# A change to a kernel

A Trainium2 kernel in raw Bass. Each change is traced through the code before it is run; then its result is given, and at the end why.

## The inputs

From the reference program:

~~~python
kernel_name = 'mk_seq_postln_d2_jaxref_r8_17a64d'
~~~

The reference program's inputs, by name, type and shape:

~~~text
L0_attn_x: float32 [8, 512, 128]
L0_attn_Wk: float32 [128, 128]
L0_attn_Wq: float32 [128, 128]
L0_attn_Wv: float32 [128, 128]
L0_attn_Wo: float32 [128, 128]
L0_attn_bo: float32 [128]
L0_attn_kln_g: float32 [8]
L0_attn_kln_b: float32 [8]
L0_attn_qln_g: float32 [8]
L0_attn_qln_b: float32 [8]
L0_ffn_gamma_x: float32 [128]
L0_ffn_gamma_slot: float32 [128]
L0_ffn_slot_embeds: float32 [8, 64, 128]
L0_ffn_w1: float32 [128, 512]
L0_ffn_w2: float32 [512, 128]
L1_attn_Wq: float32 [128, 128]
L1_attn_Wk: float32 [128, 128]
L1_attn_Wv: float32 [128, 128]
L1_attn_Wb: float32 [128, 16]
L1_attn_Wo: float32 [128, 128]
L1_attn_ln1: float32 [128]
L1_attn_ln2: float32 [128]
L1_attn_Wg: float32 [128, 512]
L1_attn_Wu: float32 [128, 512]
L1_attn_Wd: float32 [512, 128]
L1_ffn_w1_w: float32 [512, 128]
L1_ffn_w1_s: float32 [512]
L1_ffn_w2_w: float32 [512, 128]
L1_ffn_w2_s: float32 [512]
L1_ffn_h1_w: float32 [512, 512]
L1_ffn_h1_s: float32 [512]
L1_ffn_h2_w: float32 [512, 512]
L1_ffn_h2_s: float32 [512]
L1_ffn_w3_w: float32 [128, 512]
L1_ffn_w3_s: float32 [128]
~~~

## The kernel

This version passes the check below. Parts that the changes do not touch are left out, as marked.

~~~python
from contextlib import ExitStack
import numpy as np
import concourse.bass as bass
from concourse import mybir
F32 = mybir.dt.float32
F32R = mybir.dt.float32r
BF16 = mybir.dt.bfloat16
I32 = mybir.dt.int32
ALU = mybir.AluOpType
ACT = mybir.ActivationFunctionType
X = mybir.AxisListType.X
P = 128
B, S, D = 8, 512, 128
NT = S // P
NH, HD = 16, 8
NG = NH // 4
NE, NS = 8, 64
N = NE * NS
# ... lines 19 to 26 left out
QUARTER = NC // 4
X_LATE = 19
# ... lines 29 to 33 left out
LN_EPS = 1e-5
# ... lines 35 to 37 left out
RSQRT_SCALE = 64.0 / 9
CREDIT = 1
class Handoff:
# ... lines 41 to 52 left out
    def filled(self, use, i):
        return i * len(self.order) + self.order.index(use) + 1
    def emptied(self, use, i):
        return i * self.total[self.engine[use]] + self.ordinal[use]
# ... lines 57 to 65 left out
class Ring:
# ... lines 67 to 72 left out
    def wait_free(self, pe, use, now, before):
        k = [u for _, u in self.seq].index(use)
        for part, index in ((self.seq[:k], now), (self.seq, before)):
            for h, u in reversed(part):
                if h in index and self.place[u] == self.place[use]:
                    pe.wait_ge(h.taken[h.engine[u]], CREDIT + h.emptied(u, index[h]))
                    return
class Order:
    def __init__(self, eng, done, per, i, first):
        self.eng, self.sem, self.base, self.n, self.first, self.per = eng, done, i * per, 0, first, per
        self.between = None
    def mark(self, ins):
        ins.then_inc(self.sem, 1)
        self.n += 1
    def settle(self):
        self.eng.wait_ge(self.sem, self.first + self.base + self.n)
    def complete(self):
        if self.between:
            self.between()
        self.settle()
    def step(self, ins):
        self.mark(ins)
        self.complete()
    def end(self, name):
        assert self.n == self.per, (name, self.n, self.per)
def build(nc, A, out, taps=None):
    ctx = ExitStack()
    with ctx:
        def sb(name, shape, dt=F32):
            return ctx.enter_context(nc.sbuf_tensor(name, shape, dt))
        def sem(name):
            return ctx.enter_context(nc.semaphore(name))
        ps = ctx.enter_context(nc.psum_tensor("ps", [P, 8, 512], F32))
        q_rep = nc.dram_tensor("q_rep", (NH, 4, HD, S), F32, kind="Internal").ap()
        k_rep = nc.dram_tensor("k_rep", (NH, 4, HD, S), F32, kind="Internal").ap()
        proj_d = nc.dram_tensor("proj_d", (B, 3, N2, P, TS), F32, kind="Internal").ap()
# ... lines 109 to 115 stand in the diff
        mask_qk = sb("mask_qk", [P, P], BF16)
        w_qkv = sb("w_qkv", [P, 3 * D])
        w_out = sb("w_out", [P, D])
        bias_o = sb("bias_o", [P, D])
        qk_gb = sb("qk_gb", [P, 4])
        slot_T = sb("slot_T", [P, N])
        gamma_x = sb("gamma_x", [P, 1])
        gamma_s = sb("gamma_s", [P, 1])
# ... lines 124 to 126 left out
        w_mix = sb("w_mix", [P, QW])
        w_o1 = sb("w_o1", [P, D])
        ln12 = sb("ln12", [P, 2])
        late = sb("late", [P, 14 * HID])
# ... lines 131 to 136 stand in the diff
        kr = sb("kr", [P, NG, S], F32R)
        hilo = sb("hilo", [P, 2, 2, S], F32R)
        class Carve:
            def __init__(self, at=0, of=arena):
                self.at, self.of = at, of
            def take(self, *shape):
                n = int(np.prod(shape))
                ap = self.of[:, self.at:self.at + n]
                self.at += n
                assert self.at <= self.of.shape[1], self.at
                if len(shape) == 2:
                    return ap.rearrange("p (a b) -> p a b", a=shape[0])
                if len(shape) == 3:
                    return ap.rearrange("p (a b c) -> p a b c", a=shape[0], b=shape[1])
                if len(shape) == 4:
                    return ap.rearrange("p (a b c d) -> p a b c d", a=shape[0], b=shape[1], c=shape[2])
                assert len(shape) == 1
                return ap
# ... lines 155 to 194 left out
        xT = c1.take(S)
        act_T = c1.take(S)
        qk = c1.take(NT, 2 * D)
        qk_var = c1.take(P)
        qk_r = c1.take(P)
        qk_t = c1.take(P)
        v_new = c1.take(NT, D)
# ... lines 202 to 204 left out
        prob_at = c1.at
# ... lines 206 to 226 left out
        qk_sq = c1.take(NT, 2 * D)
        qk_n = qk_sq
        heads_sq = qk_sq.rearrange("p t (w d) -> p (t w) d", d=HD)
        qk_T = c1.take(2, S)
        y_sq = c1.take(NT, D)
        y_moe = c1.take(NT, D)
        x1T = c1.take(S)
        x2T = c1.take(S)
        st_e = c1.take(8, NT)
        done_e = c1.take(4, D)
        proj = c1.take(3, S)
        beta_s = c1.take(S)[0:NH, :]
# ... lines 239 to 245 stand in the diff
        slot_n = c0.take(4)
# ... lines 247 to 252 stand in the diff
        x2t = [c2.take(4, D) for _ in range(2)]
        bn2 = c2.take(4, 6)
        bn4 = c2.take(4, 6)
        o_c = c2.take(HD, TS)
        assert c2.at <= prob_at
# ... lines 258 to 285 left out
        w_s = [c2.take(QUARTER * HD, CH, HD + 1) for _ in range(2)]
        k_u = [c2.take(QUARTER * HD, HD, CH + 1) for _ in range(2)]
        live = [tile[:, :, :, CH].rearrange("p (c v) d -> p c v d", v=HD) for tile in k_u]
        v_neg = [tile[:, :, :, HD].rearrange("p (c v) j -> p c v j", v=HD) for tile in w_s]
        st_both = slot_T[:, 256:256 + 64].rearrange("p (k a b) -> p k a b", k=2, a=8)
# ... lines 291 to 298 stand in the diff
        w_taken = sem("w_taken")
        w_final = sem("w_final")
# ... lines 301 to 303 left out
        x_loaded, xT_loaded = sem("x_loaded"), sem("xT_loaded")
        x_biased = sem("x_biased")
        f_ready, f_act, f_dve = sem("f_ready"), sem("f_act"), sem("f_dve")
# ... lines 307 to 311 left out
        qk_squared, qk_normed = sem("qk_squared"), sem("qk_normed")
        split_done, split_stored = sem("split_done"), [sem("q_split_stored"), sem("k_split_stored")]
        rep_loaded = [sem("rep_loaded_low"), sem("rep_loaded_high")]
        max_placed = [sem("max_placed_low"), sem("max_placed_high")]
        k_ready, k_dve = sem("k_ready"), sem("k_dve")
        s_ready, s_taken = sem("s_ready"), sem("s_taken")
        p_arrived, p_causal = sem("p_arrived"), sem("p_causal")
        p_ready, p_taken = sem("p_ready"), sem("p_taken")
# ... lines 320 to 325 left out
        v_placed, front_done = sem("v_placed"), sem("front_done")
# ... lines 327 to 347 left out
        setup_pool = sem("setup_pool")
        counted = [g_ready, g_act, tail_done, scan_done, w_placed, v_negated, f_ready, f_act, f_dve, pv_ready, pv_act, v_placed, front_done, x_loaded, xT_loaded, x_biased, t_ready, t_act, t_dve, n_ready, n_act, n_dve, moe_done, rec_done, qk_squared, qk_normed, split_done, *split_stored, *rep_loaded, *max_placed, k_ready, k_dve, s_ready, s_taken, p_ready, p_taken, p_causal, x1_ready, xr_ready, top_ready, inv_ready, x2_ready, proj_stored, x2_stored, m_ready, m_act, m_dve, pairs_made, l_squared, l_kb, norms_done, x2_added, h_done, a1_ready, a1_act, a1_dve, a2_ready, a2_act, a2_dve, gated1, gated2, qk_made, qkd_done, om_made, om_summed, ln3_done, ln4_done, hn_done, x3_ready, x4_ready, stored, dve_done, *sc_loaded, pre_loaded, pre_stored, wy_done, *x2_loaded, h_added, h_squared, o_stored, o_loaded, hist_kept, x1_done]
        F = Handoff(f_ready, {"act": f_act, "dve": f_dve}, [],
# ... lines 351 to 356 left out
        T = Handoff(t_ready, {"act": t_act, "dve": t_dve}, [],
# ... lines 358 to 391 left out
        NX = len(x_units)
        p_units = [(g, jt, pr) for g in range(NG) for jt in range(NT) for pr in range(2)]
# ... lines 394 to 445 left out
            return (p_mix_late, p_beta_late) if beside_last(b) else (p_mix, p_beta)
        def held(b):
# ... lines 448 to 453 stand in the diff
            return [(p.pairs[:, :, r * (r - 1) // 2:r * (r - 1) // 2 + r, :], kc[:, :, 0:r, :],
                     wc[:, :, r, 0:HD].unsqueeze(2).broadcast_to([P, NC, r, HD])) for r in range(1, CH)]
# ... lines 456 to 462 left out
        def _(sp):
            def load(dst, src, loaded=w_loaded, **kw):
                sp.dma_start(dst, src, **kw).then_inc(loaded, 16)
            def load_xT(b):
                sp.dma_start(xT, A["x_T"][b, :, :]).then_inc(xT_loaded, 16)
            def load_x(b, first=False):
                if not first:
                    sp.wait_ge(f_ready, CREDIT + F.filled(f"qkv{NT - 1}", b - 1))
                    load_xT(b)
                    sp.wait_ge(x_biased, CREDIT + b)
# ... lines 473 to 490 stand in the diff
            load(w_mix[:, 3 * D:], A["L1_attn_Wb"])
            load(ln12[:, 0:1], col("L1_attn_ln1"))
            load(ln12[:, 1:2], col("L1_attn_ln2"))
            load(e_w1, A["L0_ffn_w1"])
            load(e_w2, A["L0_ffn_w2"].rearrange("(c p) d -> p c d", p=P))
# ... lines 496 to 498 left out
            sp.wait_ge(setup_pool, 4)
# ... lines 500 to 502 left out
            def replicate(b):
                def store_part(j, c, part):
                    sp.dma_start((q_rep, k_rep)[j][:, c, :, :], hilo[:, j, part, :].bitcast(F32)).then_inc(split_stored[j], 16)
                sp.wait_ge(f_dve, CREDIT + F.emptied("qT", b))
                store_part(0, 0, 0)
                store_part(0, 1, 0)
# ... lines 509 to 523 stand in the diff
                        .then_inc(rep_loaded[half], 16)
            def place_maxima(b, h):
                sp.wait_ge((f_dve, k_dve)[h], CREDIT + (F.emptied("nm0", b), K.emptied("nm1", b))[h])
                for g in range(2 * h, 2 * h + 2):
                    rows = slice(4 * NT * (g % 2), 4 * NT * (g % 2) + 4 * NT)
                    sp.dma_start(qr[24:P:32, g, :].bitcast(F32), nm_T[h][rows, :]).then_inc(max_placed[h], 16)
# ... lines 530 to 542 left out
            def load_heads(b):
# ... lines 544 to 548 left out
                else:
                    sp.wait_ge(p_ready, CREDIT + B * len(p_units))
# ... lines 551 to 560 left out
            def turn(b, kept, tail, x):
# ... lines 562 to 569 left out
                    store_x2(tail)
                place_maxima(b + 1, 0)
                if x is not None:
# ... lines 573 to 581 stand in the diff
            turn(1, None, None, 3)
            turn(2, None, 0, 4)
            turn(3, None, 1, 5)
# ... lines 585 to 628 left out
            def step(t, mlp, done, h):
                if mlp is not None:
                    turn_o(mlp, mlp == 0)
                if 2 <= t + 1 < N2:
                    load_tile(t + 1, 1 - h)
                if done is not None:
                    store_x4(done)
                if mlp is not None and t + 1 < N2:
                    sp.wait_ge(a1_dve, CREDIT + A1.emptied("fo", mlp))
                    load_x2(t + 1, 1 - h)
            sp.wait_ge(pre_stored, CREDIT + (B - 3) * 16)
            sp.wait_ge(last_stored, 16)
            for t in range(2):
                sp.dma_start(sc[t][0:P - 2 * NH, :], scan_d[t, 0:B - 2, :, :].rearrange("b h w -> (b h) w")).then_inc(sc_loaded[t], 16)
            store_x2(B - 1)
            def keep(b, cols, loaded):
                for t in range(2):
                    sp.dma_start(sc[t][b * NH:(b + 1) * NH, cols], heads_of(b).out[t * NH:(t + 1) * NH, cols]).then_inc(loaded[t], 16)
# ... lines 647 to 673 left out
            sp.wait_ge(half_applied, 2)
            sp.dma_start(out_rows[0, :, bass.ds((N2 - 1) * TS, TS), :].rearrange("j t d -> t j d"), x4[0:TS, :, :]) \
                .then_inc(stored, 16)
# ... lines 677 to 682 stand in the diff
            g.memset(ones_zeros[:, 1, :], 1.0).then_inc(setup_pool, 1)
            g.wait_ge(setup_pool, 4)
            g.affine_select(out=ident[:, :], in_=ident[:, :], compare_op=ALU.not_equal, fill=1.0,
                            base=0, pattern=[[-1, P]], channel_multiplier=1).then_inc(setup_pool, 1)
            g.affine_select(out=mask_qk[:, :], in_=mask_qk[:, :], compare_op=ALU.is_ge, fill=MASK,
# ... lines 688 to 695 stand in the diff
                g.wait_ge(qk_normed, CREDIT + b)
                g.tensor_tensor(qk_sq, qk, qk, ALU.mult).then_inc(qk_squared, 1)
            def low_part(b, j):
                g.wait_ge(f_dve, CREDIT + F.emptied(("qT", "kT")[j], b))
                g.tensor_tensor(hilo[:, j, 1, :], qk_T[:, j, :], hilo[:, j, 0, :].bitcast(F32), ALU.subtract) \
                    .then_inc(split_done, 1)
            def place_v(b):
                g.wait_ge(pv_ready, CREDIT + b * len(V.order))
                g.tensor_tensor(v_aug[:, :, :, 0:HD], v_new.rearrange("p t (h d) -> p t h d", d=HD),
                                v_aug[:, :, :, HD:HD + 1].broadcast_to([P, NT, NH, HD]), ALU.mult).then_inc(v_placed, 1)
# ... lines 706 to 711 left out
            def causal(b, gg, jt):
                g.wait_ge(p_taken, CREDIT + b * len(p_units) + gg * PU + 2 * jt + 2)
                g.sem_inc(p_arrived, 1)
# ... lines 715 to 717 left out
            def squares_heads(b, front):
                mix, _ = mix_of(b)
# ... lines 720 to 723 left out
                if front is not None:
                    g.wait_ge(f_ready, CREDIT + F.filled("kT", front))
# ... lines 726 to 749 left out
            def add_combined(b):
                g.wait_ge(t_act, CREDIT + T.emptied("mo", b))
                g.wait_ge(x1_ready, CREDIT + b + 1)
                g.tensor_tensor(y_moe, y_moe, x1, ALU.add).then_inc(moe_done, 1)
# ... lines 754 to 778 left out
            def last_slot():
                for gg in range(NG):
                    for jt in range(NT):
                        causal(B - 1, gg, jt)
                        if (gg, jt) == (0, 1):
                            squares_heads(B - 4, None)
# ... lines 785 to 793 stand in the diff
            slot(1, 0, 2, None)
            slot(2, 1, 3, None)
            with g.Fori(0, B - 4) as i:
                slot(i + 3, i + 2, i + 4, i)
            last_slot()
            def out_products(t, h, q, x3_first):
                cs = slice(q * QUARTER, (q + 1) * QUARTER)
                half, hs = q // 2, slice(q % 2 * QUARTER, (q % 2 + 1) * QUARTER)
# ... lines 802 to 823 left out
            def normalise_h(t, h):
                g.wait_ge(h_done, CREDIT + (t + 1) * DVE_H)
                g.tensor_tensor(hn, h1, st_h[:, 3, :].unsqueeze(2).broadcast_to([P, 4, D]), ALU.mult).then_inc(hn_done, 1)
                g.tensor_tensor(x2t[h], x2t[h], h1, ALU.add).then_inc(x2_added, 1)
            def step(scan, mlp, last, h, ahead=None, gated=0, x3_at=3):
                if last is not None:
                    for c in range(gated, HC):
                        gate_ab(last, c)
                if ahead is not None:
                    out_products(scan, h, 0, False)
                if mlp is not None:
                    normalise_h(mlp, 1 - h)
                    for c in range(HC):
                        gate_gu(mlp, c)
                if scan is not None:
                    if ahead is None:
                        out_products(scan, h, 0, False)
                    out_products(scan, h, 1, x3_at == 1)
                    out_products(scan, h, 2, ahead is not None)
                    if ahead is not None:
                        gate_ab(ahead, 0)
                        gate_ab(ahead, 1)
                    out_products(scan, h, 3, True)
# ... lines 847 to 857 left out
        def _(pe):
            def turn_weights(bank, srcs):
                for k, src in enumerate(srcs):
                    last = pe.transpose(ps[:, bank, k * P:(k + 1) * P], src, ident[:, :])
                return last
            def turn_mlp_weights():
                pe.wait_ge(raw_loaded, 4 * 16)
                for j, job in enumerate(s_jobs):
# ... lines 866 to 871 left out
                    turn_weights(j % 4, job).then_inc(w_ready, 1)
                pe.wait_ge(w_taken, len(s_jobs))
            def fill(use, turn):
                ring.wait_free(pe, use, *turn)
                return ps[:, ring.bank(use), :]
            def transposes(use, turn, srcs):
                bank = fill(use, turn)
                for k, src in enumerate(srcs):
# ... lines 880 to 886 stand in the diff
                if j == 0:
                    pe.wait_ge(qk_normed, CREDIT + b + 1)
                transposes(("qT", "kT")[j], turn, [qk_n[:, t, j * D:(j + 1) * D] for t in range(NT)]).then_inc(f_ready, 1)
# ... lines 890 to 896 stand in the diff
                if use in beside:
                    ring.wait_free(pe, use, *turn)
# ... lines 899 to 912 left out
            def idle_matmuls(n, bank=6):
                for _ in range(n):
                    pe.matmul(ps[:, bank, :], ident_b[:, :], mask_qk[:, :].unsqueeze(1).broadcast_to([P, 4, P]),
                              start=True, stop=True)
            def transpose_maxima(b, turn, h):
                pe.wait_ge(s_taken, CREDIT + b * NX + (h + 1) * (NX // 2))
                transposes(f"nm{h}", turn, [neg_max[:, 8 * h:8 * h + 8, :].rearrange("p h t -> p (h t)")]) \
                    .then_inc((f_ready, k_ready)[h], 1)
            def scores(b, gg, jt, turn):
                for k in range(gg * PU + 2 * jt, gg * PU + 2 * jt + 2):
                    if k == PU + 3:
                        idle_matmuls(2, ring.bank("nm1"))
                    _, _, pr = p_units[k]
# ... lines 926 to 931 left out
                    last.then_inc(p_ready, 1)
            def products(b, gg, jt):
# ... lines 934 to 937 left out
                pe.wait_ge(p_causal, CREDIT + b * NG * NT + gg * NT + jt + 1)
# ... lines 939 to 1021 left out
            def slot(b, moe, front, tail, before, last=False):
# ... lines 1023 to 1174 left out
                filled = moe is not None
                for end, piece in zip(UNITS_TO, pieces):
# ... lines 1177 to 1185 left out
                    elif filled and front is not None:
                        idle_matmuls(2)
                maxima_to(X_LATE)
                if front is not None and not filled:
# ... lines 1190 to 1214 stand in the diff
            now = slot(2, 1, 3, 0, now)
            with pe.Fori(0, B - 4) as i:
                slot(i + 3, i + 2, i + 4, i + 1, {N1: i + 2, K: i + 2, XE: i + 2, AS: i + 2, T: i + 1, F: i + 3, XL: i + 3, G: i})
            turn = slot(B - 1, B - 2, None, B - 3,
                        {N1: B - 2, K: B - 2, XE: B - 2, AS: B - 2, T: B - 3, F: B - 1, XL: B - 1, G: B - 4}, True)
# ... lines 1220 to 1227 left out
            def late_slot_logits(c):
                pe.matmul(late_bank(f"M{c}"), slot_T[:, c * P:(c + 1) * P], x1T, start=True, stop=True).then_inc(m_ready, 1)
            def late_token_logits(t):
                pe.matmul(late_bank(f"L{t}"), x1T[:, t * P:(t + 1) * P], slot_T[:, :], start=True, stop=True).then_inc(m_ready, 1)
# ... lines 1232 to 1254 left out
            pe.wait_ge(p_taken, CREDIT + B * len(p_units))
# ... lines 1256 to 1475 left out
        def _(act):
# ... lines 1477 to 1483 left out
            def take(R, use, b, dst, src, func=ACT.Copy, **kw):
                act.wait_ge(R.ready, CREDIT + R.filled(use, 0 if R is TL else b))
                bank = bank_of(R, use, b)
                return act.activation(dst, src(ps[:, bank, :]), func, **kw)
            def take_qkv(b, t):
                if t == 0:
                    act.wait_ge(qk_normed, CREDIT + b)
                    act.wait_ge(v_placed, CREDIT + b)
                take(F, f"qkv{t}", b, qk[:, t, :], lambda p: p[:, 0:2 * D])
                act.activation(v_new[:, t, :], ps[:, ring.bank(f"qkv{t}"), 2 * D:3 * D], ACT.Copy).then_inc(f_act, 1)
# ... lines 1494 to 1511 left out
            def take_logits(b, n, t):
                j, dst = {"L": (0, comb), "M": (1, disp_T)}[n]
                R, _ = moe_of(b)
# ... lines 1515 to 1517 left out
            def take_combine(b, t):
                R, _ = moe_of(b)
                take(R, f"cT{t}", b, comb_T[:, :, t * P:(t + 1) * P],
                     lambda p: p.rearrange("p (c s) -> p c s", c=4)).then_inc(R.taken["act"], 1)
            def take_gathered(b):
                R, _ = moe_of(b)
                act.wait_ge(inv_ready, CREDIT + b + 1)
                for c in range(4):
                    r = take(R, "sn", b, slots_n[:, c, :], lambda p: p[:, c * P:(c + 1) * P], ACT.Identity,
                             scale=z_inv[:, 1, c:c + 1])
                r.then_inc(R.taken["act"], 1)
            def take_slots(b):
                R, _ = moe_of(b)
                take(R, "slots", b, slots, lambda p: p, ACT.Identity, scale=gamma_x[:, 0:1]).then_inc(R.taken["act"], 1)
            def take_hidden(b, c):
                R, _ = moe_of(b)
                take(R, f"h{c}", b, (h_T if R is T else h_T_late)[:, c, :], lambda p: p, ACT.Gelu).then_inc(R.taken["act"], 1)
            def take_expert_out(b):
                R, _ = moe_of(b)
                take(R, "pr", b, done_e, lambda p: p.rearrange("p (c s) -> p c s", c=4)).then_inc(R.taken["act"], 1)
            def take_combined(b):
                act.wait_ge(inv_ready, CREDIT + b + 1)
                act.wait_ge(tail_done, CREDIT + b * DVE_TAIL)
                for t in range(NT):
                    r = take(T, "mo", b, y_moe[:, t, :], lambda p: p[:, t * D:(t + 1) * D], ACT.Identity,
                             scale=z_inv[:, 0, t:t + 1])
# ... lines 1544 to 1555 left out
            def slot(b, moe, front, tail, last=False):
# ... lines 1557 to 1616 left out
                    take_expert_out(moe)
                if b is not None:
                    act.activation(warm[:, :], ident[:, 0:1], ACT.Exp)
# ... lines 1620 to 1627 stand in the diff
            slot(2, 1, 3, 0)
            with act.Fori(0, B - 4) as i:
                slot(i + 3, i + 2, i + 4, i + 1)
# ... lines 1631 to 1639 left out
            def square_heads(b):
                act.wait_ge(norms_done, CREDIT + b * DVE_NORMS)
                mix, _ = mix_of(b)
                act.activation(heads_sq.rearrange("p (w t) d -> p w t d", w=2),
                               mix[:, 0:2 * HD, :].rearrange("p (w d) t -> p w t d", w=2), ACT.Square).then_inc(l_squared, 1)
# ... lines 1645 to 1838 left out
        def _(v):
            def rsqrt_steps(o, y, x, t):
                yield o.mark(v.tensor_scalar(y.bitcast(I32), x.bitcast(I32), -0.5, RSQRT_SEED, ALU.mult, ALU.add))
                yield o.mark(v.tensor_tensor(t, y, y, ALU.mult))
                yield o.mark(v.scalar_tensor_tensor(t, t, -0.5, x, ALU.mult, ALU.mult))
                yield o.mark(v.scalar_tensor_tensor(y, t, 1.5, y, ALU.add, ALU.mult))
                yield o.mark(v.tensor_tensor(t, y, y, ALU.mult))
                yield o.mark(v.tensor_tensor(t, t, x, ALU.mult))
                yield o.mark(v.scalar_tensor_tensor(t, t, -10.0 / 3, t, ALU.add, ALU.mult))
                yield o.mark(v.scalar_tensor_tensor(y, t, 5.0, y, ALU.add, ALU.mult))
            def rsqrt(o, y, x, t):
                for _ in rsqrt_steps(o, y, x, t):
                    o.complete()
# ... lines 1852 to 1869 left out
            def apply(o, dst, y, s, root):
                for t in range(NT):
                    r = v.tensor_scalar(dst[:, t, :], y[:, t, :], s[:, 0, t:t + 1], root[:, t:t + 1], ALU.subtract, ALU.mult)
                    if t < NT - 1:
                        o.mark(r)
                return r
# ... lines 1876 to 1905 stand in the diff
            def arrived(R, use, b):
                v.wait_ge(R.ready, CREDIT + R.filled(use, 0 if R is TL else b))
                return ps[:, bank_of(R, use, b), :]
# ... lines 1909 to 1915 stand in the diff
                v.tensor_tensor(qk_n.rearrange("p t (g d) -> p (t g) d", d=HD),
                                qk.rearrange("p t (g d) -> p (t g) d", d=HD),
                                qk_r.unsqueeze(2).broadcast_to([P, P, HD]), ALU.mult).then_inc(qk_normed, 1)
# ... lines 1919 to 1927 stand in the diff
                r.then_inc(f_dve, 1)
            def maximum(b, use):
                k = int(use[1:])
                it, pr, gs = x_units[k]
                v.wait_ge(s_ready, CREDIT + b * NX + k + 1)
# ... lines 1933 to 1935 left out
                v.tensor_reduce(heads[:, 2 * pr:2 * pr + 2, gs[0]:gs[-1] + 1],
                                ps[:, at:at + 2, 0:len(gs) * w].rearrange("p q (n w) -> p q n w", w=w),
                                X, ALU.max, negate=True).then_inc(s_taken, 1)
            def take_maxima(b, h):
                v.wait_ge(max_placed[h], CREDIT + b * 32)
                v.tensor_copy(nm_T[h].bitcast(F32R), arrived((F, K)[h], f"nm{h}", b)[0:2 * NH, 0:P]) \
                    .then_inc((f_dve, k_dve)[h], 1)
# ... lines 1943 to 1965 left out
            def top(b, n, t):
                R, _ = moe_of(b)
                v.tensor_reduce(neg_top[:, "LM".index(n), t:t + 1], arrived(R, f"{n}{t}", b), X, ALU.max, negate=True) \
                    .then_inc(top_ready, 1)
            def take_dispatch(b, c):
                R, _ = moe_of(b)
# ... lines 1972 to 2077 left out
            def advance(o, steps, n):
                for _ in range(n):
                    o.settle()
                    if next(steps, o) is o:
                        return
# ... lines 2083 to 2212 left out
            def border_tokens(fold):
# ... lines 2214 to 2260 left out
                advance(*fold_of(last), DVE_WY + 1)
                scale_queries(last)
                for _ in score_products(last):
# ... lines 2264 to 2277 stand in the diff
            slot(3, 2, 4, 1, 0, None)
            with v.Fori(0, B - 5) as i:
                slot(i + 4, i + 3, i + 5, i + 2, i + 1, i)
# ... lines 2281 to 2284 left out
            v.wait_ge(setup_dve, DVE_SETUP + 1)
            def arrived2(H, use, t):
                v.wait_ge(H.ready, CREDIT + H.filled(use, t))
                return ps[:, ring2.bank(use), :]
            def scan(t, h, o):
                v.wait_ge(sc_loaded[h], CREDIT + (t - h) * 16 + 48)
                kt = s_kd[h].rearrange("p d (c j) -> p c d j", j=CH)
                for c in range(NC):
                    half, at = c // QUARTER % 2, c % QUARTER
# ... lines 2294 to 2310 left out
            def sum_out(t, half, r):
                if half == 0:
                    v.wait_ge(o_stored, CREDIT + t * 16)
                v.wait_ge(om_made, CREDIT + t * 8 + 4 * half + r + 1)
# ... lines 2315 to 2317 left out
            def residual_h(t, h, meanwhile):
                v.wait_ge(x2_loaded[h], CREDIT + (t - h) * 16 + 32)
                v.tensor_tensor(h1, arrived2(A1, "wo", t).rearrange("p (b d) -> p b d", d=D), x2t[h], ALU.add).then_inc(h_added, 1)
# ... lines 2321 to 2325 left out
            def roots(t, which):
# ... lines 2327 to 2415 left out
            step(None, 7, 5, 0)
            step(None, None, 6, 1)
# ... lines 2418 to 2426 stand in the diff
DVE_WY = 9
DVE_SCAN = 4 * NC
# ... lines 2429 to 2433 left out
def kernel(**inputs):
    import concourse.bacc as bacc
    from concourse.bass_utils import run_bass_kernel_spmd
    nc = bacc.Bacc("TRN2", target_bir_lowering=False, num_devices=1)
# ... lines 2438 to 2443 stand in the diff
        args[name] = nc.dram_tensor(f"in_{name}", a.shape, mybir.dt.from_np(a.dtype), kind="ExternalInput").ap()
    shape, dtype = _OUTS[0]
    out = nc.dram_tensor("out_0", shape, mybir.dt.from_np(np.dtype(dtype)), kind="ExternalOutput").ap()
# ... lines 2447 to 2449 left out
~~~

## The check

Each version is built for the chip and then run in the instruction-level simulator with its race detector on. The run must end, and the outputs must be finite and agree with the reference within bounds. A version can fail by a data race, a semaphore race, a deadlock, NaN or inf, wrong values, a read of memory that it has not written, or a refusal by the build. The simulator fills memory that was never written with NaN and refuses most reads of bytes that still belong to an earlier tile.

## Change 1, to the kernel above

~~~diff
--- before.py
+++ after.py
@@ -109,7 +109,6 @@
         beta_d = nc.dram_tensor("beta_d", (B, N2, NH, TS), F32, kind="Internal").ap()
         scan_d = nc.dram_tensor("scan_d", (N2, B, NH, SCW), F32, kind="Internal").ap()
         o_d = nc.dram_tensor("o_d", (B, P, TS), F32, kind="Internal").ap()
-        gb_d = nc.dram_tensor("gb_d", (4, NH, HD), F32, kind="Internal").ap()
         x2_d = nc.dram_tensor("x2_d", (B, NT, P, D), F32, kind="Internal").ap()
         ident = sb("ident", [P, P])
         ident_b = sb("ident_b", [P, P], BF16)
@@ -131,6 +130,7 @@
         f_s = sb("f_s", [P, 4, HC])
         f_s3 = sb("f_s3", [P, 1])
         warm = sb("warm", [P, 1])
+        blank = sb("blank", [P, P], BF16)
         ARENA = 36736
         arena = sb("arena", [P, ARENA])
         qr = sb("qr", [P, NG, S], F32R)
@@ -239,7 +239,6 @@
         p_beta_late = c1.take(TS)
         nm_T = [c1.take(P)[0:2 * NH, :], x2T[0:2 * NH, 0:P]]
         c0 = Carve(moe_at)
-        raw_w = c0.take(4, P)
         raw_slot = c0.take(4, P)
         centre = c0.take(2 * NH)
         slot_sq = c0.take(4, P)
@@ -247,6 +246,13 @@
         slot_r = c0.take(4)
         slot_t = c0.take(4)
         ones_zeros = c0.take(2, S)
+        rows_of = c0.take(2 * HD)
+        copy_of = c0.take(4)
+        sign = c0.take(2)
+        low_gb = c0.take(4)
+        low_of = [qk_T[:, 0, :], qk_T[:, 1, :], act_T, x1T]
+        four_fold = Carve(prob_at).take(2 * NG, NT, P)
+        high_of = [hilo[:, k // 2, k % 2, :] for k in range(4)]
         c2 = Carve()
         sc = [c2.take(SCW) for _ in range(2)]
         s_wu, s_kd, s_qc, s_qkd = zip(*(parts(tile) for tile in sc))
@@ -291,8 +297,10 @@
         st_h, st4 = st_both[:, 0], st_both[:, 1]
         st3 = slot_T[:, 320:352].rearrange("p (a b) -> p a b", a=8)
         w_att, w_gb, w_first = sem("w_att"), sem("w_gb"), sem("w_first")
-        att_turned, slot_turned, att_taken, slot_taken = (
-            sem("att_turned"), sem("slot_turned"), sem("att_taken"), sem("slot_taken"))
+        slot_turned, att_taken, slot_taken = sem("slot_turned"), sem("att_taken"), sem("slot_taken")
+        blanked, gb_scaled, act_credited = sem("blanked"), sem("gb_scaled"), sem("act_credited")
+        tile_squared, tile_summed, qk_taken, scaled_four = sem("tile_squared"), sem("tile_summed"), sem("qk_taken"), sem("scaled_four")
+        parts_made, high_made, spread_ready, first_placed = sem("parts_made"), sem("high_made"), sem("spread_ready"), sem("first_placed")
         w_loaded = sem("w_loaded")
         consts = sem("consts")
         w_ready = sem("w_ready")
@@ -448,6 +456,8 @@
             return b - 1 if isinstance(b, int) and b >= B - 2 else b
         by_time = lambda mix, j: mix[:, j * HD:(j + 1) * HD, :].rearrange("p d t -> p t d")
         along = lambda r: r.unsqueeze(2).broadcast_to([P, TS, HD])
+        spread_order = [(0, 0, 4), (0, 1, 5), (1, 0, 7), (1, 1, 0), (0, 2, 4), (1, 2, 5), (0, 3, 7), (1, 3, 4)]
+        by_vector = (1,)
         def pair_rows(p):
             kc = p.kc.rearrange("p (c j) d -> p c j d", j=CH)
             wc = p.wu.rearrange("p (c j) w -> p c j w", j=CH)
@@ -473,18 +483,15 @@
                 sp.dma_start(xb, A["L0_attn_x"][bass.ds(b, 1), :, :].rearrange("o (t p) d -> p (o t) d", p=P)) \
                     .then_inc(x_loaded, 16)
             col = lambda n: A[n].rearrange("(d o) -> d o", o=1)
-            for j, n in enumerate(("Wq", "Wk", "Wv", "Wo")):
-                load(raw_w[:, j, :], A[f"L0_attn_{n}"], w_att)
-            load_xT(0)
+            load(w_qkv[:, :], A["qkv_T"], w_att)
+            load(xT, A["x_T"][0, :, :], w_att)
+            load(qk_gb[:, :], A["qk_rows"], w_gb)
             load_x(0, True)
-            for j, n in enumerate(("qln_g", "qln_b", "kln_g", "kln_b")):
-                load(gb_d[j, :, :], A[f"L0_attn_{n}"].partition_broadcast(NH), w_gb)
             load(raw_slot, A["L0_ffn_slot_embeds"].rearrange("e t d -> (e t) d").rearrange("(c p) d -> p c d", p=P), w_first)
             load(gamma_x[:, :], col("L0_ffn_gamma_x"), w_first)
             load(gamma_s[:, :], col("L0_ffn_gamma_slot"), w_first)
             load(bias_o[:, :], A["L0_attn_bo"].partition_broadcast(P), w_first)
-            sp.wait_ge(w_gb, 4 * 16)
-            load(qk_gb[:, :], gb_d.rearrange("j h d -> (h d) j"), w_first, allow_slow_non_contiguous=True)
+            load(w_out[:, :], A["out_T"])
             load(f_s3[:, :], col("L1_ffn_w3_s"))
             for j, n in enumerate(("Wq", "Wk", "Wv")):
                 load(w_mix[:, j * D:(j + 1) * D], A[f"L1_attn_{n}"])
@@ -509,15 +516,14 @@
                 sp.wait_ge(f_dve, CREDIT + F.emptied("kT", b))
                 store_part(1, 0, 0)
                 store_part(1, 2, 0)
-                sp.wait_ge(split_done, CREDIT + 2 * b + 1)
+                sp.wait_ge(split_done, CREDIT + 2 * b - 1)
                 store_part(0, 2, 1)
-                sp.wait_ge(split_done, CREDIT + 2 * b + 2)
+                sp.wait_ge(split_done, CREDIT + 2 * b)
                 store_part(1, 1, 1)
             def load_half(b, half):
-                if b > 0:
-                    sp.wait_ge(p_ready, CREDIT + (b - 1) * len(p_units) + (half + 1) * (len(p_units) // 2))
+                sp.wait_ge(p_ready, CREDIT + (b - 1) * len(p_units) + (half + 1) * (len(p_units) // 2))
                 for j, dst in enumerate((qr, kr)):
-                    sp.wait_ge(split_stored[j], CREDIT + (b + 1) * 48)
+                    sp.wait_ge(split_stored[j], CREDIT + b * 48)
                     gs = slice(2 * half, 2 * half + 2)
                     sp.dma_start(dst[:, gs, :].bitcast(F32),
                                  (q_rep, k_rep)[j].rearrange("(g h) c d t -> (h c d) g t", g=NG)[:, gs, :]) \
@@ -573,9 +579,8 @@
                     load_x(x)
                 if tail is not None:
                     load_heads(tail)
-            replicate(0)
-            load_half(0, 0)
-            load_half(0, 1)
+            sp.wait_ge(att_taken, 1)
+            sp.wait_ge(act_credited, 1)
             load_x(1)
             place_maxima(0, 0)
             turn(0, None, None, 2)
@@ -677,6 +682,8 @@
             sp.wait_ge(stored, CREDIT + N2 * 32)
         @block.gpsimd
         def _(g):
+            for x in counted[2::3]:
+                g.sem_inc(x, CREDIT)
             g.memset(ident[:, :], 0.0).then_inc(setup_pool, 1)
             g.memset(mask_qk[:, :], 0.0).then_inc(setup_pool, 1)
             g.memset(ones_zeros[:, 0, :], 0.0).then_inc(setup_pool, 1)
@@ -688,8 +695,8 @@
                             base=0, pattern=[[-1, P]], channel_multiplier=1).then_inc(setup_pool, 1)
             g.wait_ge(setup_pool, 6)
             g.tensor_copy(ident_b[:, :], ident[:, :]).then_inc(setup_pool, 1)
-            for x in counted:
-                g.sem_inc(x, CREDIT)
+            g.wait_ge(att_taken, 1)
+            g.wait_ge(act_credited, 1)
             g.memset(v_aug, 1.0).then_inc(setup_pool, 1)
             def squares(b):
                 g.wait_ge(f_act, CREDIT + F.emptied(f"qkv{NT - 1}", b))
@@ -785,9 +792,8 @@
                 squares_heads(B - 3, None)
             g.wait_ge(setup_pool, 8)
             g.wait_ge(w_first, W_FIRST * 16)
-            squares(0)
-            low_part(0, 0)
-            low_part(0, 1)
+            g.wait_ge(first_placed, 2 * NG)
+            g.wait_ge(f_act, CREDIT + F.emptied(f"qkv{NT - 1}", 0))
             place_v(0)
             add_bias(0, True)
             slot(0, None, 1, None)
@@ -880,7 +886,7 @@
                     last = pe.transpose(bank[0:src.shape[1], k * P:(k + 1) * P], src, ident[:, :])
                 return last
             def project_qkv(b, turn, t):
-                pe.wait_ge(xT_loaded, CREDIT + (b + 1) * 16)
+                pe.wait_ge(xT_loaded, CREDIT + b * 16)
                 pe.matmul(fill(f"qkv{t}", turn)[:, 0:3 * D], xT[:, t * P:(t + 1) * P], w_qkv[:, :],
                           start=True, stop=True).then_inc(f_ready, 1)
             def transpose_qk(b, turn, j):
@@ -890,7 +896,10 @@
             def scores_for_maxima(b, use, turn):
                 k = int(use[1:])
                 if k in (0, NX // 2):
-                    pe.wait_ge(rep_loaded[k * 2 // NX], CREDIT + (b + 1) * 32)
+                    if isinstance(b, int) and b == 0:
+                        pe.wait_ge(first_placed, NG * (1 + k * 2 // NX))
+                    else:
+                        pe.wait_ge(rep_loaded[k * 2 // NX], CREDIT + b * 32)
                 it, pr, gs = x_units[k]
                 pairs.wait_free(pe, use, *turn)
                 at = pairs.bank(use)
@@ -1190,25 +1199,45 @@
                     idle_matmuls(4)
                 return now
             first = ({F: 0, XL: 0}, {})
+            def blank_matmuls(n):
+                for _ in range(n):
+                    pe.matmul(ps[:, 6, :], blank[:, :], blank[:, :].unsqueeze(1).broadcast_to([P, 4, P]), start=True, stop=True)
+            pe.wait_ge(blanked, 1)
+            blank_matmuls(7)
+            pe.wait_ge(att_taken, 1)
+            pe.wait_ge(w_att, 2 * 16)
+            for t in range(NT):
+                pe.matmul(ps[:, t, 0:3 * D], xT[:, t * P:(t + 1) * P], w_qkv[:, :], start=True, stop=True).then_inc(f_ready, 1)
+            blank_matmuls(10)
             pe.wait_ge(setup_pool, 7)
-            pe.wait_ge(w_att, 4 * 16)
-            turn_weights(6, [raw_w[:, j, :] for j in range(4)]).then_inc(att_turned, 1)
-            pe.wait_ge(att_taken, 1)
-            for t in range(NT):
-                project_qkv(0, first, t)
-            pe.wait_ge(w_final, 1)
-            turn_weights(6, [raw_slot[:, j, :] for j in range(4)]).then_inc(slot_turned, 1)
-            transpose_qk(0, first, 0)
-            transpose_qk(0, first, 1)
-            pe.wait_ge(slot_taken, 1)
-            idle_matmuls(38)
-            pe.wait_ge(split_stored[1], CREDIT + 48)
-            idle_matmuls(12)
+            pe.wait_ge(act_credited, 1)
+            def spread_heads(i):
+                j, g, bank = spread_order[i]
+                if i < 7:
+                    pe.wait_ge(scaled_four, i + 1)
+                else:
+                    pe.wait_ge(qk_normed, CREDIT + 1)
+                if i == 3:
+                    pe.wait_ge(f_act, CREDIT + F.emptied(f"qkv{NT - 1}", 0))
+                if i >= 4:
+                    pe.wait_ge(first_placed, (1, 2, 3, 5)[i - 4])
+                for t in range(NT):
+                    r = pe.transpose(ps[:, bank, t * P:(t + 1) * P], four_fold[:, i, t, :], ident[:, :])
+                r.then_inc(spread_ready if i < 6 else f_ready, 1)
+            for i in range(4):
+                spread_heads(i)
+            blank_matmuls(8)
             for k in range(X_LATE):
                 idle_matmuls(2)
                 scores_for_maxima(0, f"x{k}", first)
+                if 1 <= k < 5:
+                    spread_heads(3 + k)
                 if k == NM_AT:
                     transpose_maxima(0, first, 0)
+                if k == X_LATE - 3:
+                    pe.wait_ge(w_final, 1)
+                    turn_weights(5, [raw_slot[:, j, :] for j in range(4)]).then_inc(slot_turned, 1)
+            pe.wait_ge(slot_taken, 1)
             now = slot(0, None, 1, None, first[0])
             pe.wait_ge(w_final, 2)
             now = slot(1, 0, 2, None, now)
@@ -1620,8 +1649,33 @@
                     take_x1(b)
                 if moe is not None:
                     take_combined(moe)
+            for x in counted[1::3]:
+                act.sem_inc(x, CREDIT)
+            act.wait_ge(blanked, 1)
+            act.activation(warm[:, :], blank[:, 0:1], ACT.Exp).then_inc(act_credited, 1)
+            act.wait_ge(setup_pool, 1)
+            act.wait_ge(att_taken, 1)
             for t in range(NT):
-                take_qkv(0, t)
+                act.wait_ge(f_ready, CREDIT + F.filled(f"qkv{t}", 0))
+                act.activation(qk_sq[:, t, :], ps[:, t, 0:2 * D], ACT.Square).then_inc(tile_squared, 1)
+            for t in range(NT):
+                r = act.activation(qk[:, t, :], ps[:, t, 0:2 * D], ACT.Copy)
+            r.then_inc(qk_taken, 1)
+            for t in range(NT):
+                act.activation(v_new[:, t, :], ps[:, t, 2 * D:3 * D], ACT.Copy).then_inc(f_act, 1)
+            act.wait_ge(gb_scaled, 1)
+            for i, (j, g, bank) in enumerate(spread_order):
+                if i in by_vector:
+                    continue
+                if i < 6:
+                    act.wait_ge(spread_ready, i + 1)
+                else:
+                    act.wait_ge(f_ready, CREDIT + F.filled(("qT", "kT")[j], 0))
+                if i >= 4:
+                    act.wait_ge(first_placed, i - 3)
+                for dst, gb in ((high_of[i % 4], qk_gb), (low_of[i % 4], low_gb)):
+                    act.activation(dst, ps[:, bank, :], ACT.Identity, scale=gb[:, 2 * j:2 * j + 1],
+                                   bias=gb[:, 2 * j + 1:2 * j + 2]).then_inc(parts_made, 1)
             act.wait_ge(setup_pool, 8)
             slot(0, None, 1, None)
             slot(1, 0, 2, None)
@@ -1876,30 +1930,73 @@
             def scaled(dst, y, s, n):
                 return v.tensor_tensor(dst, y, s.unsqueeze(2).broadcast_to([P, n, D]), ALU.mult)
             def centre_weights(o):
-                v.wait_ge(att_turned, 1)
-                o.step(v.tensor_reduce(centre, ps[:, 6, 0:2 * D].rearrange("p (g d) -> p g d", d=HD), X, ALU.add))
+                v.wait_ge(w_att, 2 * 16)
+                qk_w = w_qkv[:, 0:2 * D].rearrange("p (g d) -> p g d", d=HD)
+                o.step(v.tensor_reduce(centre, qk_w, X, ALU.add))
                 o.step(v.tensor_scalar(centre, centre, -1.0 / HD, None, ALU.mult))
-                o.step(v.tensor_tensor(w_qkv[:, 0:2 * D].rearrange("p (g d) -> p g d", d=HD),
-                                       ps[:, 6, 0:2 * D].rearrange("p (g d) -> p g d", d=HD),
-                                       centre.unsqueeze(2).broadcast_to([P, 2 * NH, HD]), ALU.add))
-                o.step(v.tensor_copy(w_qkv[:, 2 * D:3 * D], ps[:, 6, 2 * D:3 * D]))
-                v.tensor_copy(w_out[:, :], ps[:, 6, 3 * D:4 * D]).then_inc(att_taken, 1)
+                v.tensor_tensor(qk_w, qk_w, centre.unsqueeze(2).broadcast_to([P, 2 * NH, HD]), ALU.add).then_inc(att_taken, 1)
+            def make_signs(o):
+                v.wait_ge(act_credited, 1)
+                v.wait_ge(setup_pool, 6)
+                o.step(v.tensor_reduce(rows_of, ident[:, :].rearrange("p (n d) -> p n d", d=HD), X, ALU.add))
+                o.step(v.tensor_reduce(copy_of, rows_of.rearrange("p (q c) -> p c q", c=4), X, ALU.add))
+                o.step(v.tensor_tensor(sign, copy_of[:, 0:1].broadcast_to([P, 2]), copy_of[:, 1:3], ALU.add))
+                o.mark(v.tensor_tensor(sign[:, 0:1], sign[:, 0:1], copy_of[:, 2:3], ALU.subtract))
+                o.mark(v.tensor_tensor(sign[:, 1:2], sign[:, 1:2], copy_of[:, 1:2], ALU.subtract))
+                v.wait_ge(w_gb, 16)
+                o.step(v.tensor_scalar(qk_gb[:, :], qk_gb[:, :], float(D) ** -0.25, None, ALU.mult))
+                o.mark(v.tensor_scalar(low_gb[:, 0:2], qk_gb[:, 0:2], copy_of[:, 2:3], None, ALU.mult))
+                o.step(v.tensor_scalar(low_gb[:, 2:4], qk_gb[:, 2:4], copy_of[:, 1:2], None, ALU.mult))
+                v.tensor_tensor(low_gb[:, 3:4], low_gb[:, 3:4], copy_of[:, 3:4], ALU.add).then_inc(gb_scaled, 1)
+            def first_norms():
+                o = Order(v, front_done, DVE_FRONT, 0, CREDIT)
+                for t in range(NT):
+                    v.wait_ge(tile_squared, t + 1)
+                    r = v.tensor_reduce(qk_var[:, t * 2 * NH:(t + 1) * 2 * NH], qk_sq[:, t, :].rearrange("p (g d) -> p g d", d=HD),
+                                        X, ALU.add)
+                    if t < NT - 1:
+                        r.then_inc(tile_summed, 1)
+                o.mark(r)
+                v.wait_ge(tile_summed, NT - 1)
+                o.settle()
+                o.step(v.tensor_scalar(qk_var, qk_var, RSQRT_SCALE / HD, RSQRT_SCALE * LN_EPS, ALU.mult, ALU.add))
+                rsqrt(o, qk_r, qk_var, qk_t)
+                v.wait_ge(qk_taken, 1)
+                o.end('DVE_FRONT')
+            def scale_four(i):
+                j, g, _ = spread_order[i]
+                q = 4 * HD * g + j * D
+                roots = qk_r.rearrange("p (t n) -> p t n", t=NT)[:, :, q // HD:q // HD + 4]
+                for t in range(NT):
+                    r = v.tensor_tensor(four_fold[:, i, t, :].rearrange("p (q c d) -> p q c d", c=4, d=HD),
+                                        qk[:, t, q:q + 4 * HD].rearrange("p (q d) -> p q d", d=HD).unsqueeze(2).broadcast_to([P, 4, 4, HD]),
+                                        roots[:, t, :].unsqueeze(2).unsqueeze(3).broadcast_to([P, 4, 4, HD]), ALU.mult)
+                r.then_inc(scaled_four if i < 7 else qk_normed, 1)
+            def place_heads(i):
+                j, g, bank = spread_order[i]
+                if i in by_vector:
+                    v.wait_ge(spread_ready, i + 1)
+                    for dst, gb in ((high_of[i % 4], qk_gb), (low_of[i % 4], low_gb)):
+                        v.tensor_scalar(dst, ps[:, bank, :], gb[:, 2 * j:2 * j + 1], gb[:, 2 * j + 1:2 * j + 2],
+                                        ALU.mult, ALU.add).then_inc(high_made, 1)
+                    v.wait_ge(high_made, 2 * by_vector.index(i) + 2)
+                else:
+                    v.wait_ge(parts_made, 2 * sum(n not in by_vector for n in range(i + 1)))
+                v.scalar_tensor_tensor((qr, kr)[j][:, g, :], high_of[i % 4].bitcast(F32), sign[:, j:j + 1], low_of[i % 4],
+                                       ALU.mult, ALU.add).then_inc(first_placed, 1)
             def norm_slots(o):
                 v.wait_ge(w_first, W_FIRST * 16)
-                o.step(v.tensor_tensor(slot_sq, raw_slot, raw_slot, ALU.mult))
-                o.step(v.tensor_reduce(slot_n, slot_sq, X, ALU.add))
-                o.step(v.tensor_scalar(slot_n, slot_n, 1e-24, RSQRT_SCALE, ALU.max, ALU.mult))
-                rsqrt(o, slot_r, slot_n, slot_t)
-                o.step(v.tensor_scalar(slot_r, slot_r, float(D) ** 0.5, None, ALU.mult))
-                o.step(scaled(raw_slot, raw_slot, slot_r, 4))
-                o.step(v.tensor_tensor(gamma_s[:, :], gamma_s[:, :], gamma_x[:, :], ALU.mult))
-                v.tensor_scalar(qk_gb[:, :], qk_gb[:, :], float(D) ** -0.25, None, ALU.mult).then_inc(w_final, 1)
+                yield o.mark(v.tensor_tensor(slot_sq, raw_slot, raw_slot, ALU.mult))
+                yield o.mark(v.tensor_reduce(slot_n, slot_sq, X, ALU.add))
+                yield o.mark(v.tensor_scalar(slot_n, slot_n, 1e-24, RSQRT_SCALE, ALU.max, ALU.mult))
+                yield from rsqrt_steps(o, slot_r, slot_n, slot_t)
+                yield o.mark(v.tensor_scalar(slot_r, slot_r, float(D) ** 0.5, None, ALU.mult))
+                yield o.mark(scaled(raw_slot, raw_slot, slot_r, 4))
+                v.tensor_tensor(gamma_s[:, :], gamma_s[:, :], gamma_x[:, :], ALU.mult).then_inc(w_final, 1)
             def finish_weights(o):
                 v.wait_ge(slot_turned, 1)
-                v.tensor_scalar(slot_T[:, :], ps[:, 6, :], gamma_s[:, 0:1], None, ALU.mult).then_inc(slot_taken, 1)
                 v.wait_ge(w_final, 1)
-                take_qk_T(0, 0)
-                take_qk_T(0, 1)
+                v.tensor_scalar(slot_T[:, :], ps[:, 5, :], gamma_s[:, 0:1], None, ALU.mult).then_inc(slot_taken, 1)
                 v.wait_ge(w_loaded, W_REST * 16)
                 v.tensor_scalar(w_mix[:, :], w_mix[:, :], ln12[:, 0:1], None, ALU.mult).then_inc(w_final, 1)
                 o.end('DVE_SETUP')
@@ -1909,7 +2006,7 @@
             def norms(b, between=None):
                 o = Order(v, front_done, DVE_FRONT, b, CREDIT)
                 o.between = between
-                v.wait_ge(qk_squared, CREDIT + b + 1)
+                v.wait_ge(qk_squared, CREDIT + b)
                 o.step(v.tensor_reduce(qk_var, qk_sq.rearrange("p t (g d) -> p (t g) d", d=HD), X, ALU.add))
                 o.step(v.tensor_scalar(qk_var, qk_var, RSQRT_SCALE / HD, RSQRT_SCALE * LN_EPS, ALU.mult, ALU.add))
                 rsqrt(o, qk_r, qk_var, qk_t)
@@ -1919,9 +2016,9 @@
                 o.end('DVE_FRONT')
             def take_qk_T(b, j):
                 if j == 0:
-                    v.wait_ge(split_done, CREDIT + 2 * b)
+                    v.wait_ge(split_done, CREDIT + 2 * b - 2)
                     for stored_all in split_stored:
-                        v.wait_ge(stored_all, CREDIT + b * 48)
+                        v.wait_ge(stored_all, CREDIT + b * 48 - 48)
                 for dst in (qk_T[:, j, :], hilo[:, j, 0, :]):
                     r = v.tensor_scalar(dst, arrived(F, ("qT", "kT")[j], b), qk_gb[:, 2 * j:2 * j + 1],
                                         qk_gb[:, 2 * j + 1:2 * j + 2], ALU.mult, ALU.add)
@@ -2264,14 +2361,34 @@
                     pass
                 sum_scores(last)
             o = Order(v, setup_dve, DVE_SETUP, 0, 0)
+            v.memset(blank[:, :], 0.0).then_inc(blanked, 1)
+            for x in counted[0::3]:
+                v.sem_inc(x, CREDIT)
             centre_weights(o)
-            norm_slots(o)
-            norms(0)
-            finish_weights(o)
+            make_signs(o)
+            first_norms()
+            for i in range(4):
+                scale_four(i)
+            for i in range(4):
+                place_heads(i)
+            scale_four(4)
+            scale_four(5)
+            slots_normed = norm_slots(o)
             for k in range(X_LATE):
                 maximum(0, f"x{k}")
+                if k < 2:
+                    scale_four(6 + k)
+                if 2 <= k < 6:
+                    place_heads(k + 2)
+                if k == 6:
+                    v.wait_ge(first_placed, 2 * NG)
+                    v.sem_inc(f_dve, 2)
                 if k == NM_AT:
                     take_maxima(0, 0)
+                if k == X_LATE - 2:
+                    finish_weights(o)
+                if k >= 2:
+                    advance(o, slots_normed, 1)
             slot(0, None, 1, None, None, None)
             slot(1, 0, 2, None, None, None)
             slot(2, 1, 3, 0, None, None)
@@ -2418,9 +2535,9 @@
             norm_last(N2 - 1, 1)
 Q_TURNED, K_TURNED = (1, 3), (2, 0)
 AT_Y, AT_H_FIRST, AT_H, AT_X, AT_S, AT_FIRST = 4, 21, 26, 54, 60, 44
-W_FIRST = 5
-W_REST = 1 + 4 + 2 + 2 + 1 + 4
-DVE_SETUP = 18
+W_FIRST = 4
+W_REST = 1 + 1 + 4 + 2 + 2 + 1 + 4
+DVE_SETUP = 23
 DVE_FRONT = 10
 DVE_TAIL = 27
 DVE1 = 24
@@ -2438,6 +2555,9 @@
     arrays, args = {}, {}
     laid = dict(inputs)
     laid["x_T"] = np.swapaxes(np.asarray(inputs["L0_attn_x"]), 1, 2)
+    laid["qkv_T"] = np.concatenate([np.asarray(inputs[f"L0_attn_{n}"]).T for n in ("Wq", "Wk", "Wv")], axis=1)
+    laid["out_T"] = np.asarray(inputs["L0_attn_Wo"]).T
+    laid["qk_rows"] = np.stack([np.tile(np.asarray(inputs[f"L0_attn_{n}"]), NH) for n in ("qln_g", "qln_b", "kln_g", "kln_b")], axis=1)
     for name, value in laid.items():
         a = np.ascontiguousarray(value)
         arrays[f"in_{name}"] = a
~~~

### Trace

1. The hunks, in order.
 - `gb_d` goes; `blank` (bf16, 256 bytes a partition) comes.
 - `c0` loses `raw_w` (512 words) and gains `rows_of`, `copy_of`, `sign`, `low_gb` (28 words). `four_fold` (4096 words at `prob_at`), `low_of` and `high_of` are aliases.
 - There are new semaphores, `spread_order` and `by_vector`.
 - SP: host-transposed `qkv_T`, `out_T`, `qk_rows`; batch 0 has no `replicate` or `load_half`; thresholds shift by one batch.
 - Credits are split three ways over DVE, ACT and Pool.
 - Pool: no squares or low parts for batch 0.
 - PE: blank matmuls, direct qkv into banks 0-3, eight `spread_heads`, slot weights turned in bank 5.
 - ACT: squares, copies, high/low parts.
 - DVE: signs, first norms, fourfold scaling, placement, slot norm as a generator. `W_FIRST`, `W_REST` and `DVE_SETUP` change.

2. Load counts. `w_att` receives `w_qkv` and `xT`: 32, matching `2 * 16`. `w_gb` receives 16. `w_first` receives `raw_slot`, two gammas and `bias_o`: 4. `w_out` moves to `w_loaded`, and `W_REST` grows by one. Can PE use `w_out` too early in slot 0? DVE waits `w_loaded` in `finish_weights` at k=17, before `maximum` 18 and all later ones. `transpose_maxima(…, 1)` waits `s_taken` for all NX, so anything PE does past it is ordered after the load.

3. Credits. `f_ready` is index 6 (DVE), `f_act` 7 (ACT), `f_dve` 8 (Pool), `front_done` 12 (DVE), `x_loaded` 13 (ACT), `qk_normed` 25 (ACT). PE increments `f_ready` only after `att_taken`, which follows the DVE credits. DVE passes `act_credited` and `setup_pool` 6 in `make_signs` before touching Pool or ACT credited names. ACT waits `setup_pool` 1 and `att_taken`. SP waits `att_taken` and `act_credited`; its Pool-credited `f_dve` is raised by DVE only after `setup_pool` 6. Pool waits both after its memsets. PE waits `setup_pool` 7 and `act_credited` before the spreads. The early `x_loaded` DMA adds 16, and a wait for `CREDIT + 16` needs both parts. There is no startup cycle: `blanked` comes first, ACT needs only that for `act_credited`, and Pool's memsets need nothing.

4. Sign arithmetic. `rows_of[p, n]` is 1 where p//8 = n. The view `"p (q c) -> p c q"` reduces over q, so `copy_of[p, c]` marks (p//8)%4 = c, matching the `(q c d)` layout of `four_fold`. `sign[:,0]` = c0+c1−c2 and `sign[:,1]` = c0+c2−c1. `low_gb` is q times c2 and k times c1, with c3 added to the k bias.
 The q rows become hi, hi, y−hi, 0 and the k rows hi, y−hi, hi, 1. The old stores were q: 0,1 high, 2 low; k: 0,2 high, 1 low. The maxima go to row 24, which multiplies k's 1. The layouts agree. `np.tile(…, NH)` repeats with period 8, so the scale columns also fit the 32-row head blocks.

5. Same-engine reads. The Trainium skill's Vector page says a DRAIN does not protect a read after write. The two `sign` marks are settled by the following `step`. The last write of `low_gb[:, 3:4]` has no settle, and DVE reads columns 0 and 1 of `low_gb` in `place_heads(1)`. `place_heads(0)` first waits `parts_made` 2, which ACT raises after `gb_scaled`; that chain orders it. `first_norms` waits `tile_summed` 3, then settles the last reduction. Its count is 1+1+8 = 10 = `DVE_FRONT`.

6. Setup count. `centre_weights` marks 2; `make_signs` marks 3+2+1+1+1 = 8; `norm_slots` marks 3+8+2 = 13. The sum is 23. `advance` runs once per k from 2: thirteen yields fill k=2..14, and k=15 issues `gamma_s` with `w_final`. PE at k=16 waits `w_final` 1 and turns `raw_slot`; DVE at k=17 waits `slot_turned`. By then n is 23, so `o.end` holds. Each advance settles before the next dependent step.

7. First four spreads. Banks are 4, 5, 7, 0. Bank 0 held qkv0; i=3 waits the fourth `f_act`, after all ACT reads of banks 0-3 in order. ACT takes 0, 2, 3 and DVE takes 1. `place_heads(2)` needs `parts_made` 4 (n=0,2) and `place_heads(3)` needs 6. `high_made` reaches 2 for i=1. x0 waits `first_placed` 4: exactly g 0 and 1 of q and k.

8. Later spreads. i=4 (bank 4) waits placement 1; i=5 (bank 5) waits 2; i=6 (bank 7) waits 3; i=7 (bank 4) waits 5, hence after i=4's parts were read. ACT reuses `high_of[i % 4]` after `first_placed` i−3, which is the previous user.
 Can the loop lock? DVE scales 6 and 7 at k=0,1. PE issues spread 4 after x1, and DVE places it after x2's maximum. Spread 7, after PE's x4, waits placement 5, made at DVE's k=2; that needs x2 and spread 4 only. DVE's `place_heads(7)` at k=5 follows. No wait points back. The upper half waits `first_placed` 8. The bank pairs used by `pairs` are in left-out lines, so their distance from 4, 5 and 7 is not established by print.

9. Handoff counts. `f_ready` gets four qkv plus i=6 (qT) and i=7 (kT). `f_act` gets 4. At k=6 DVE waits all eight placements, then adds 2 to `f_dve`, standing for qT and kT, before `take_maxima`. `qk_normed` gets one. Without batch 0, b=1 has `qk_squared` CREDIT+1, `split_done` CREDIT+1 then +2, `split_stored` CREDIT+48, `rep_loaded` CREDIT+32 and `xT_loaded` CREDIT+16: each is the first real increment of its kind. `take_qk_T(1)` waits CREDIT+0 and is separated from ACT's and its own use of `hilo` by the placements.

10. Buffers. `xT` is reloaded after the fourth `f_ready`. `qk` for batch 1 waits `qk_normed` CREDIT+1, after the last `scale_four` in DVE order. `qk_sq` for batch 1 is gated by the same. `v_new` waits `v_placed` CREDIT+1. Pool's `place_v(0)` waits `f_act` and `setup_pool` 8. `four_fold` is read by PE before slot 0's scores, whose `p_ready` follows in PE order. Does it run into something behind `prob_at`? The sizes there are left out; `v_new` lies in front of it.

11. Operands. `scale_four` uses three free dimensions on each operand; q = 32g+128j stays under 256, and `roots` starts at 16j+4g of 32. ACT and DVE read PSUM one tensor at a time. PE writes 384 or 512 fp32 in one bank. Pool touches no PSUM. All are legal.

12. Weighing. Every printed count, sign and chain closes. The riskiest new access is the reuse of banks and of `high_of`/`low_of` for i=4..7 beside the running maxima, closed by `pe.wait_ge(first_placed, (1, 2, 3, 5)[i - 4])` and `act.wait_ge(first_placed, i - 3)`. What remains open is the extent of `four_fold` and the `pairs` banks, in left-out lines. The forecast is a pass, with a data race as the main alternative.

Verdict before the run: it passes the check (chance of passing: 75 in 100).

### Result

The version passed the check. It also gave the right result on a Trainium2 chip.

## Why change 1 passed

A near version failed with a semaphore race:

~~~text
SemaphoreRace: DVE (I-8144) waits for semaphore $156 s_ready >= 2, which can be met by Pool (I-547) (incremented it to 1), PE (I-1548) (incremented it to 2) and also by PE (I-1548) (incremented it to 2), PE (I-1556) (incremented it to 3): on hardware the wait may pass after either.
~~~

From that version to this one (the hunks that bear on the fault; 10 others are left out):

~~~diff
--- before.py
+++ after.py
@@ -681,4 +683,6 @@
         @block.gpsimd
         def _(g):
+            for x in counted[2::3]:
+                g.sem_inc(x, CREDIT)
             g.memset(ident[:, :], 0.0).then_inc(setup_pool, 1)
             g.memset(mask_qk[:, :], 0.0).then_inc(setup_pool, 1)
@@ -692,6 +696,6 @@
             g.wait_ge(setup_pool, 6)
             g.tensor_copy(ident_b[:, :], ident[:, :]).then_inc(setup_pool, 1)
-            for x in counted[2::3]:
-                g.sem_inc(x, CREDIT)
+            g.wait_ge(att_taken, 1)
+            g.wait_ge(act_credited, 1)
             g.memset(v_aug, 1.0).then_inc(setup_pool, 1)
             def squares(b):
~~~

`maximum` on DVE waits for `s_ready` with `CREDIT` in the threshold, so the credit must be ordered before DVE's wait, or before each PE increment that the wait does not count, unless that increment is ordered after the wait. In `counted`, `s_ready` has index 35, and 35 mod 3 is 2, so Pool gives its credit through `counted[2::3]`.

The near version ran that loop after the `ident_b` copy. DVE waited only for `setup_pool` 6, and even PE's `setup_pool` 7 came from the copy, ahead of the credits. The message shows the result. `s_ready >= 2` could be met by Pool I-547 plus PE I-1548, or by PE I-1548 and I-1556, if the counts are reached in another order. That rule, one wait with two possible sets of increments, comes from the message.

Here the loop is the first thing Pool does, before the memsets. The sixth `setup_pool` increment follows those memsets in Pool's program, and `v.wait_ge(setup_pool, 6)` in `make_signs` precedes every `maximum`. PE passes `setup_pool` 7 before its scores. The ACT third is covered by `act_credited`, which ACT raises after its own `sem_inc` loop. The DVE third is covered by `att_taken`, raised after DVE's loop. PE's early `f_ready` increments wait for `att_taken`.

The trace in hindsight. The forecast was right. Step 3 decided it: it assigned the credits by index and closed the Pool third with "DVE passes act_credited and setup_pool 6 in make_signs". It never named `s_ready`, and step 12 ranked bank and `high_of` reuse as the riskiest access, whereas the near run failed on credit order.

Step 1 is false in "28 words": `rows_of`, `copy_of`, `sign` and `low_gb` take 16 + 4 + 2 + 4 = 26.

The result settles the two doubts left open on left-out lines for this check: what lies behind `prob_at` under `four_fold` in step 10, and the banks of `pairs` in step 8.

To carry over. When initial semaphore credits are split over several engines, check for each third that the crediting loop stands before an increment which either the engine that waits on the credited semaphore has waited for ahead of that wait, or every other counting engine waits for ahead of any increment that a wait does not count, unless that uncounted increment is ordered after the wait.
